# A change to a kernel

A Trainium2 kernel in raw Bass. Each change is traced through the code before it is run; then its result is given, and at the end why.

## The inputs

From the reference program:

~~~python
kernel_name = 'mk_adj_resnorm_d2_adj_r2_9dc927'
~~~

The reference program's inputs, by name, type and shape:

~~~text
x: float32 [4096, 128]
adj: float32 [4096, 4096]
L0_gnn_gat_W: float32 [3, 128, 128]
L0_gnn_gat_a: float32 [3, 256, 1]
L0_gnn_edge_Wih: float32 [384, 128]
L0_gnn_edge_Whh: float32 [384, 128]
L0_gnn_edge_bih: float32 [384]
L0_gnn_edge_bhh: float32 [384]
L0_gnn_node_Wih: float32 [384, 128]
L0_gnn_node_Whh: float32 [384, 128]
L0_gnn_node_bih: float32 [384]
L0_gnn_node_bhh: float32 [384]
L1_gnn_W: float32 [128, 128]
~~~

## The kernel

This version passes the check below. Parts that the changes do not touch are left out, as marked.

~~~python
from contextlib import ExitStack
import numpy as np
import concourse.bass as bass
from concourse import mybir
from concourse.alu_op_type import AluOpType as ALU
F32 = mybir.dt.float32
F32R = mybir.dt.float32r
BF16 = mybir.dt.bfloat16
I32 = mybir.dt.int32
ACT = mybir.ActivationFunctionType
AX_X = mybir.AxisListType.X
P = 128
N = 4096
H = 128
HEADS = 3
TILES = N // P
CHUNK = 512
CHUNKS = N // CHUNK
ROWS = CHUNK // P
GROUP = 4
GROUPS = TILES // GROUP
# ... lines 22 to 38 left out
def wait(engine, semaphore, count):
    if not isinstance(count, int) or count > 0:
        engine.wait_ge(semaphore, count)
# ... lines 42 to 45 left out
def score_phase(nc, io, dram, x_rows):
    with ExitStack() as stack:
# ... lines 48 to 60 left out
        adj_t = sbuf("p0_adj_t", [P, RING, ROWS, GROUP, P])
        high = sbuf("p0_high", [P, RING, ROWS, GROUP, P], F32R)
        low = sbuf("p0_low", [P, 2, ROWS, GROUP, P], F32R)
        signs = sbuf("p0_signs", [P, RING, ROWS, GROUP, P], BF16)
        negative = sbuf("p0_negative", [P, 2, ROWS, GROUP, P], BF16)
        diag = sbuf("p0_diag", [P, 2, CHUNK])
        diag_x = sbuf("p0_diag_x", [P, CHUNK])
        sums = sbuf("p0_sums", [P, 2, CHUNK])
        terms = sbuf("p0_terms", [P, 2, CHUNK])
        raw = sbuf("p0_raw", [SCORES, 2, CHUNK])
        scores = sbuf("p0_scores", [SCORES, 2, CHUNK])
        most = sbuf("p0_most", [1, CHUNK])
        flag = sbuf("p0_flag", [1, 1], I32)
        ps_sums = [psum(f"p0_ps_sums{i}", [P, CHUNK]) for i in range(2)]
        ps_masks = [psum(f"p0_ps_masks{i}", [P, CHUNK]) for i in range(2)]
        ps_scores = psum("p0_ps_scores", [P, CHUNK])
        ps_setup = psum("p0_ps_setup", [P, CHUNK])
        ps_diag = [psum(f"p0_ps_diag{i}", [P, CHUNK]) for i in range(2)]
# ... lines 79 to 109 left out
        def _(sync):
# ... lines 111 to 115 left out
            def load_chunk(c):
                for g in range(GROUPS):
                    slot = g % RING
                    wait(sync, parts_ready, GROUPS * c + g - RING + 1)
                    sync.dma_start(
                        adj_t[:, slot],
                        io["adj_t"][bass.ds(c * ROWS, ROWS), :, g * GROUP:(g + 1) * GROUP, :]
                        .rearrange("j p c r -> p j c r")).then_inc(in_adj[slot], 16)
            load_chunk(0)
            with sync.Fori(1, CHUNKS) as c:
                load_chunk(c)
# ... lines 127 to 130 left out
        def _(act):
            def load_diag(c, half):
                act.dma_start(diag[:, half], io["diag_row"][:, bass.ds(c * CHUNK, CHUNK)]
                              .broadcast_to([P, CHUNK])).then_inc(in_diag[half], 16)
# ... lines 135 to 138 left out
            def store(c, half, last):
                act.wait_ge(sums_ready, c + 1)
                act.dma_start(dram["sums"][:, bass.ds(c * CHUNK, CHUNK)], sums[:, half]) \
                   .then_inc(out_sums[half], 16)
                act.wait_ge(scores_ready, c + 1)
                act.dma_start(dram["scores"][:, bass.ds(c * CHUNK, CHUNK)], scores[:, half]) \
                   .then_inc(out_scores[half], 16)
                if not last:
                    load_diag(c + 2, half)
            def chunk(c, half, former, last):
                for g in range(GROUPS):
# ... lines 150 to 154 left out
                    if former and g == 5:
                        raw_scores(c - 1, 1 - half)
                    if former and g == 7:
                        store(c - 1, 1 - half, last)
# ... lines 159 to 170 left out
            with act.Fori(2, CHUNKS // 2 - 1) as i:
                chunk(2 * i, 0, True, False)
                chunk(2 * i + 1, 1, True, False)
            chunk(CHUNKS - 2, 0, True, False)
            chunk(CHUNKS - 1, 1, True, True)
            raw_scores(CHUNKS - 1, 1)
            store(CHUNKS - 1, 1, True)
            for half in range(2):
                act.wait_ge(out_sums[half], 16 * CHUNKS // 2)
                act.wait_ge(out_scores[half], 16 * CHUNKS // 2)
        @block.vector
        def _(dve):
# ... lines 183 to 223 left out
            def neighbour_sums(c, half, i):
                nc.vector.tensor_tensor(diag_x[:], diag[:, half], x_cols[:, bass.ds(c * CHUNK, CHUNK)],
# ... lines 226 to 240 left out
            def chunk(c, half, i, former):
                d, d_half, d_i = c - 1, 1 - half, i if half else i - 1
                for g in range(GROUPS):
# ... lines 244 to 251 left out
                    if former and g == 1:
                        diag_scores(d, d_half, d_i)
                    if former and g == 2:
                        mask_sums(d, d_half)
                    if former and g == 3:
                        neighbour_sums(d, d_half, d_i)
                    if former and g == 4:
                        count_negative(d, d_half)
                    if former and g == 6:
                        final_scores(d, d_half, d_i)
# ... lines 262 to 265 left out
            with dve.Fori(2, CHUNKS // 2) as i:
                chunk(2 * i, 0, i, True)
                chunk(2 * i + 1, 1, i, True)
            c, i = CHUNKS - 1, CHUNKS // 2 - 1
# ... lines 270 to 274 left out
            dve.wait_ge(most_ready, CHUNKS)
            nc.vector.tensor_reduce(flag[:], most[:], AX_X, ALU.max).then_inc(flag_ready, 1)
        @block.tensor
        def _(pe):
# ... lines 279 to 296 left out
            def chunk(c, half, former):
                wait(pe, sums_ready, c - 1)
                wait(pe, terms_ready, c - 1)
                nc.tensor.matmul(ps_diag[half][:], wa_placed[:], x_cols[:, bass.ds(c * CHUNK, CHUNK)],
                                 start=True, stop=True).then_inc(diag_summed, 1)
                for g in range(GROUPS):
                    slot = g % RING
                    pe.wait_ge(parts_ready, GROUPS * c + g + 1)
                    for k in range(GROUP):
                        t = g * GROUP + k
# ... lines 307 to 316 left out
                    if former and g == 2:
# ... lines 318 to 320 left out
            with pe.Fori(1, CHUNKS // 2) as i:
                chunk(2 * i, 0, True)
                chunk(2 * i + 1, 1, True)
            score_sum(CHUNKS - 1, 1)
def attention_phase(nc, io, dram, x_rows):
    with ExitStack() as stack:
# ... lines 327 to 343 left out
        with ExitStack() as plain:
# ... lines 345 to 349 left out
            any_weighted = place("p1_any_weighted", [P, 2, GROUP, P])
# ... lines 351 to 355 left out
        adj_t = sbuf("p1_adj_t", [P, RING, GROUP, P])
        weighted = sbuf("p1_weighted", [P, 2, GROUP, HEADS, P])
        ps_att = [psum(f"p1_ps_att{i}", [P, GROUP, HEADS, P]) for i in range(2)]
        ps_gathered = psum("p1_ps_gathered", [P, CHUNK])
        ps_support = psum("p1_ps_support", [P, CHUNK])
# ... lines 361 to 394 left out
        def _(sync):
            def load_any(t):
                wait(sync, weighted_ready, HEADS * GROUPS * t)
                sync.dma_start(any_rows[:], io["adj"][bass.ds(t * P, P), :]).then_inc(in_any_rows, 16)
                sync.dma_start(any_adj_t[:], io["adj_t"][bass.ds(t, 1)].rearrange("j p c r -> p (j c) r")) \
# ... lines 400 to 405 left out
            def load_quarter(t, q):
                wait(sync, rows_summed, QUARTERS * (t - 1) + q + 1)
                wait(sync, quarter_masked, QUARTERS * (t - 1) + q + 1)
                sync.dma_start(stage[:, q], io["adj"][bass.ds(t * P, P), q * QUARTER:(q + 1) * QUARTER]) \
                    .then_inc(in_stage[q], 16)
            def load_turned(t, g):
                slot = g % RING
                wait(sync, weighted_ready, GROUPS * t + g - RING + 1)
                sync.dma_start(
                    adj_t[:, slot],
                    io["adj_t"][bass.ds(t, 1), :, g * GROUP:(g + 1) * GROUP, :]
# ... lines 417 to 433 left out
            with sync.If(negative > 0):
# ... lines 435 to 440 left out
                with sync.Fori(1, TILES) as t:
                    load_any(t)
            with sync.Else():
# ... lines 444 to 447 left out
                with sync.Fori(1, TILES - 3) as t:
# ... lines 449 to 452 left out
        def _(pool):
# ... lines 454 to 456 left out
            def mask_tile(t, slot):
# ... lines 458 to 463 left out
                own = absent[:, slot, bass.ds(t * P, P)]
# ... lines 465 to 482 left out
            with pool.If(negative > 0):
                add_heads(0)
                with pool.Fori(1, TILES) as t:
                    add_heads(t)
            with pool.Else():
# ... lines 488 to 491 left out
                with pool.Fori(1, TILES // 2 - 1) as i:
# ... lines 493 to 496 left out
        def _(act):
            def sum_rows(t, q):
                act.wait_ge(in_stage[q], 16 * (t + 1))
                wait(act, rows_summed, QUARTERS * t + q)
                nc.scalar.activation(spare[:], stage[:, q], ACT.Copy,
                                     accum_out=row_parts[:, q, bass.ds(t, 1)]).then_inc(rows_summed, 1)
# ... lines 503 to 527 left out
            def store_support(t, slot, i):
# ... lines 529 to 533 left out
                act.dma_start(dram["support"][:, bass.ds(t * P, P)], support_t[:, slot]) \
# ... lines 535 to 551 left out
            with act.If(negative > 0):
# ... lines 553 to 557 left out
                with act.Fori(1, TILES) as t:
# ... lines 559 to 562 left out
            with act.Else():
# ... lines 564 to 570 left out
                with act.Fori(1, TILES // 2 - 1) as i:
# ... lines 572 to 581 left out
        def _(dve):
# ... lines 583 to 596 left out
            def weigh(t, g):
# ... lines 598 to 603 left out
                nc.vector.tensor_tensor(weighted[:, g % 2], ps_att[g % 2][:],
                                        tile.unsqueeze(2).broadcast_to([P, GROUP, HEADS, P]), ALU.mult) \
                  .then_inc(weighted_ready, 1)
            def invert(t, slot, former=1):
                dve.wait_ge(att_ready, HEADS * (t + 1))
                wait(dve, by_head_ready, t - former)
# ... lines 610 to 614 left out
            def mask_any(t):
# ... lines 616 to 619 left out
                settled(0, nc.vector.tensor_reduce(row_parts[:, 0, bass.ds(t, 1)], any_rows[:], AX_X, ALU.add))
                own = any_rows[:, bass.ds(t * P, P)]
                settled(1, nc.vector.tensor_tensor(own, own, any_off_diag[:], ALU.mult))
                for h in range(HEADS):
# ... lines 624 to 639 left out
                    for g in range(GROUPS):
# ... lines 641 to 643 left out
                        nc.vector.tensor_tensor(any_weighted[:, g % 2], ps_att[g % 2][:, :, 0, :],
                                                any_adj_t[:, g * GROUP:(g + 1) * GROUP], ALU.mult) \
                          .then_inc(weighted_ready, 1)
                invert(t, 0, former=0)
# ... lines 648 to 663 left out
            with dve.If(negative > 0):
# ... lines 665 to 668 left out
                with dve.Fori(1, TILES) as t:
                    mask_any(t)
            with dve.Else():
# ... lines 672 to 690 left out
                with dve.Fori(1, TILES // 2 - 1) as i:
# ... lines 692 to 694 left out
        def _(pe):
            pe.wait_ge(in_const, 32)
            def turn(t, slot, g):
# ... lines 698 to 701 left out
                for k in range(GROUP):
                    c = g * GROUP + k
# ... lines 704 to 707 left out
            def gather(t, g):
# ... lines 709 to 711 left out
                for k in range(GROUP):
                    c = g * GROUP + k
# ... lines 714 to 728 left out
            def any_tile(t):
                for h in range(HEADS):
# ... lines 731 to 733 left out
                    for g in range(GROUPS):
                        m = GROUPS * (HEADS * t + h) + g
                        wait(pe, weighted_ready, m - 1)
                        for k in range(GROUP):
                            c = g * GROUP + k
# ... lines 739 to 742 left out
                        for k in range(GROUP):
                            c = g * GROUP + k
# ... lines 745 to 766 left out
            with pe.If(negative > 0):
                any_tile(0)
                with pe.Fori(1, TILES) as t:
                    any_tile(t)
            with pe.Else():
                turn(0, 0, 0)
                pair(0, True, False)
                with pe.Fori(1, TILES // 2 - 1) as i:
# ... lines 775 to 778 left out
def update_phase(nc, io, dram, x_rows, out):
    with ExitStack() as stack:
# ... lines 781 to 805 left out
        adj_t = sbuf("p3_adj_t", [P, RING, ROWS, GROUP, P])
        low = sbuf("p3_low", [P, RING, ROWS, GROUP, P], F32R)
        with ExitStack() as cells:
            place, _, _ = memory(nc, cells)
            support = place("p2_support", [H, 2, CELLS, CHUNK])
            state = place("p2_state", [H, 2, CHUNK])
            reset = place("p2_reset", [H, CHUNK])
            update = place("p2_update", [H, CHUNK])
            half_state = place("p2_half_state", [H, CHUNK])
            gated = place("p2_gated", [H, CHUNK])
            pre = place("p2_pre", [H, CHUNK])
            new = place("p2_new", [H, CHUNK])
            change = place("p2_change", [H, CHUNK])
            scaled = place("p2_scaled", [H, CHUNK])
            cell_out = place("p2_cell_out", [H, CELLS, CHUNK])
            both = place("p2_both", [H, CHUNK])
        high = sbuf("p3_high", [P, RING, ROWS, GROUP, P], F32R)
        gathered = sbuf("p3_gathered", [H, CHUNK])
        relu = sbuf("p3_relu", [P, ROWS, H])
        second = sbuf("p3_second", [P, ROWS, H])
        second_stats = sbuf("p3_stats", [P, ROWS, nc.vector.BN_STATS_DIM])
        second_moments = sbuf("p3_moments", [P, ROWS, 2])
        second_variance = sbuf("p3_variance", [P, ROWS])
        root = sbuf("p3_root", [P, ROWS])
        second_inverse = sbuf("p3_inverse", [P, ROWS])
        result = sbuf("p3_result", [P, 2, ROWS, H])
        gates = [[psum(f"p2_gate{c}{g}", [P, CHUNK]) for g in range(4)] for c in range(CELLS)]
        turned = gates[1][0]
        ps_gathered = gates[0][0:2]
        ps_out = [bank[:].rearrange("p (j h) -> p j h", j=ROWS) for bank in gates[0][2:4]]
        in_const = semaphore("p2_in_const")
        in_chunk = [semaphore(f"p2_in_chunk{i}") for i in range(2)]
        bias_step = semaphore("p2_bias_step")
        bias_ready = semaphore("p2_bias_ready")
        gates_summed = semaphore("p2_gates_summed")
        act_gates = semaphore("p2_act_gates")
        gated_ready = semaphore("p2_gated_ready")
        pre_ready = semaphore("p2_pre_ready")
        new_ready = semaphore("p2_new_ready")
        change_ready = semaphore("p2_change_ready")
        scaled_ready = semaphore("p2_scaled_ready")
        cell_ready = semaphore("p2_cell_ready")
        both_ready = semaphore("p2_both_ready")
        both_turned = semaphore("p2_both_turned")
        mixed_ready = semaphore("p2_mixed_ready")
        stats_ready = semaphore("p2_stats_ready")
        moments_ready = semaphore("p2_moments_ready")
        end_step = semaphore("p2_end_step")
        roots_ready = semaphore("p2_roots_ready")
        inverse_ready = semaphore("p2_inverse_ready")
        normed = semaphore("p2_normed")
        scaled_high_ready = semaphore("p3_scaled_high_ready")
        scaled_low_ready = semaphore("p3_scaled_low_ready")
        in_w1 = semaphore("p3_in_w1")
        in_adj = [semaphore(f"p3_in_adj{i}") for i in range(RING)]
        high_ready = semaphore("p3_high_ready")
        low_ready = semaphore("p3_low_ready")
        group_done = semaphore("p3_group_done")
        own_ready = semaphore("p3_own_ready")
        chunk_done = semaphore("p3_chunk_done")
        gathered_ready = semaphore("p3_gathered_ready")
        out_summed = semaphore("p3_out_summed")
        relu_ready = semaphore("p3_relu_ready")
        second_ready = semaphore("p3_second_ready")
        second_stats_ready = semaphore("p3_stats_ready")
        second_moments_ready = semaphore("p3_moments_ready")
        variance_ready = semaphore("p3_variance_ready")
        root_ready = semaphore("p3_root_ready")
        second_inverse_ready = semaphore("p3_inverse_ready")
        result_ready = semaphore("p3_result_ready")
        out_done = [semaphore(f"p3_out_done{i}") for i in range(2)]
        passed = semaphore("p2_passed")
        block = stack.enter_context(nc.Block())
        @block.sync
        def _(sync):
            for c, cell in enumerate(("edge", "node")):
                sync.dma_start(w_in[:, c], io[f"{cell}_w_in"]).then_inc(in_const, 16)
                sync.dma_start(w_state[:, c], io[f"{cell}_w_state"]).then_inc(in_const, 16)
                sync.dma_start(bias_in[:, c], io[f"{cell}_bias_in"]).then_inc(in_const, 16)
                sync.dma_start(bias_state[:, c], io[f"{cell}_bias_state"]).then_inc(in_const, 16)
            sync.dma_start(identity[:], io["identity"]).then_inc(in_const, 16)
            sync.dma_start(diag[:], io["diag_cols"]).then_inc(in_const, 16)
            sync.dma_start(row_parts[:], dram["row_parts"]).then_inc(in_const, 16)
            def pair(i):
                for half in range(2):
                    c = 2 * i + half
                    wait(sync, cell_ready, 2 * (c - 1))
                    wait(sync, gates_summed, 2 * (c - 1))
                    wait(sync, change_ready, 2 * (c - 1))
                    at = bass.ds(c * CHUNK, CHUNK)
                    sync.dma_start(support[:, half, 0], dram["sums"][:, at]).then_inc(in_chunk[half], 16)
                    sync.dma_start(support[:, half, 1], dram["support"][:, at]).then_inc(in_chunk[half], 16)
                    sync.dma_start(state[:, half], io["x_cols"][:, at]).then_inc(in_chunk[half], 16)
            pair(0)
# ... lines 900 to 906 stand in the diff
                    sync.dma_start(
# ... lines 908 to 916 stand in the diff
                pool.wait_ge(new_ready, n + 1)
                wait(pool, scaled_ready, n)
                nc.gpsimd.tensor_tensor(change[:], state[:, half], new[:], ALU.subtract) \
                  .then_inc(change_ready, 1)
            def pair(i):
                for half in range(2):
                    for k in range(CELLS):
                        cell(CELLS * (2 * i + half) + k, half)
                    c = 2 * i + half
                    pool.wait_ge(cell_ready, CELLS * (c + 1))
                    wait(pool, both_turned, c)
                    nc.gpsimd.tensor_tensor(both[:], cell_out[:, 0], cell_out[:, 1], ALU.add) \
                      .then_inc(both_ready, 1)
            pool.wait_ge(in_chunk[0], 48)
            pool.wait_ge(in_chunk[1], 48)
            pair(0)
            with pool.Fori(1, CHUNKS // 2) as i:
                for half in range(2):
                    pool.wait_ge(in_chunk[half], 48 * (i + 1))
                pair(i)
            def own_rows(c):
                wait(pool, chunk_done, c)
                at = bass.ds(c * ROWS, ROWS)
                nc.gpsimd.tensor_tensor(own[:], scaled_high[:, at, :].bitcast(F32),
                                        scaled_low[:, at, :].bitcast(F32), ALU.add).then_inc(own_ready, 1)
            pool.wait_ge(scaled_low_ready, TILES)
            own_rows(0)
            with pool.Fori(1, CHUNKS) as c:
                own_rows(c)
        @block.scalar
        def _(act):
            act.wait_ge(bias_ready, 1)
            def cell(n, k):
                ps = gates[k]
                act.wait_ge(gates_summed, n + 1)
                wait(act, gated_ready, n)
                wait(act, scaled_ready, n)
                nc.scalar.activation(reset[:], ps[0][:], ACT.Tanh, bias=bias_half[:, k, 0:1], scale=0.5)
                nc.scalar.activation(half_state[:], ps[3][:], ACT.Identity,
                                     bias=bias_state_half[:, k, 2:3], scale=0.5)
                nc.scalar.activation(update[:], ps[1][:], ACT.Tanh, bias=bias_half[:, k, 1:2], scale=0.5) \
                  .then_inc(act_gates, 1)
                act.wait_ge(pre_ready, n + 1)
                wait(act, change_ready, n)
                wait(act, cell_ready, n)
                nc.scalar.activation(new[:], pre[:], ACT.Tanh, bias=bias_in[:, k, 2:3]) \
                  .then_inc(new_ready, 1)
            for k in range(CELLS):
                cell(k, k)
            with act.Fori(1, CHUNKS) as c:
                for k in range(CELLS):
                    cell(CELLS * c + k, k)
            act.wait_ge(end_step, 5)
            nc.scalar.activation(roots[:, 0], variance[:], ACT.Sqrt)
            nc.scalar.activation(roots[:, 1], row_sum[:, 2], ACT.Sqrt).then_inc(roots_ready, 1)
            def scale_rows(g):
                for t in range(g * GROUP, (g + 1) * GROUP):
                    act.wait_ge(normed, t + 1)
                    nc.scalar.activation(scaled_high[:, t], mixed[:, t], ACT.Copy,
                                         scale=inverse[:, 1, t:t + 1]).then_inc(scaled_high_ready, 1)
            def gather_end(c, half):
                act.wait_ge(chunk_done, c + 1)
                wait(act, out_summed, c)
                nc.scalar.copy(gathered[:], ps_gathered[half][:]).then_inc(gathered_ready, 1)
            def positive(c, half):
                act.wait_ge(out_summed, c + 1)
                wait(act, second_ready, c)
                for j in range(ROWS):
                    last = nc.scalar.activation(relu[:, j], ps_out[half][:, j], ACT.Relu,
                                                scale=inverse[:, 1, bass.ds(c * ROWS + j, 1)])
                last.then_inc(relu_ready, 1)
# ... lines 988 to 997 stand in the diff
                    slot, n = g % RING, GROUPS * c + g
                    if not former:
                        scale_rows(g)
                    act.wait_ge(in_adj[slot], 16 * (GROUPS // RING * c + g // RING + 1))
                    wait(act, group_done, n - RING + 1)
# ... lines 1003 to 1014 stand in the diff
            with act.Fori(1, CHUNKS // 2) as i:
                chunk(2 * i, 0, True)
                chunk(2 * i + 1, 1, True)
# ... lines 1018 to 1026 stand in the diff
            nc.vector.tensor_tensor(bias_sum[:], bias_in[:], bias_state[:], ALU.add).then_inc(bias_step, 1)
            nc.vector.tensor_scalar(bias_state_half[:], bias_state[:], 0.5, None, ALU.mult)
            dve.wait_ge(bias_step, 1)
            nc.vector.tensor_scalar(bias_half[:], bias_sum[:], 0.5, None, ALU.mult).then_inc(bias_ready, 1)
            def gate(n, k):
                ps = gates[k]
                dve.wait_ge(act_gates, n + 1)
                nc.vector.scalar_tensor_tensor(gated[:], reset[:], 1.0, half_state[:], ALU.add, ALU.mult) \
                  .then_inc(gated_ready, 1)
                dve.wait_ge(gated_ready, n + 1)
                wait(dve, new_ready, n)
                nc.vector.tensor_tensor(pre[:], ps[2][:], gated[:], ALU.add).then_inc(pre_ready, 1)
            def blend(c, n, k):
                dve.wait_ge(change_ready, n + 1)
                nc.vector.scalar_tensor_tensor(scaled[:], update[:], 1.0, change[:], ALU.add, ALU.mult) \
                  .then_inc(scaled_ready, 1)
                dve.wait_ge(scaled_ready, n + 1)
                wait(dve, both_ready, c)
                nc.vector.scalar_tensor_tensor(cell_out[:, k], scaled[:], 0.5, new[:], ALU.mult, ALU.add) \
                  .then_inc(cell_ready, 1)
            def mix(c):
                dve.wait_ge(both_turned, c + 1)
                for j in range(ROWS):
                    last = nc.vector.scalar_tensor_tensor(
                        mixed[:, bass.ds(c * ROWS + j, 1), :].rearrange("p j h -> p (j h)"),
                        turned[:, j * P:(j + 1) * P], diag[:, bass.ds(c * ROWS + j, 1)],
                        x_rows[:, bass.ds(c * ROWS + j, 1), :].rearrange("p j h -> p (j h)"),
                        ALU.mult, ALU.add)
                last.then_inc(mixed_ready, 1)
            def row_stats(c):
                wait_apart(dve, mixed_ready, c + 1, passed)
                for j in range(ROWS):
                    last = nc.vector.bn_stats(
                        stats[:, bass.ds(c * ROWS + j, 1), :].rearrange("p j s -> p (j s)"),
                        mixed[:, bass.ds(c * ROWS + j, 1), :].rearrange("p j h -> p (j h)"))
                last.then_inc(stats_ready, 1)
            def chunk(c, former):
                n = CELLS * c
                gate(n, 0)
                if former:
                    mix(c - 1)
                blend(c, n, 0)
                if former:
                    row_stats(c - 1)
                gate(n + 1, 1)
                blend(c, n + 1, 1)
            chunk(0, False)
            with dve.Fori(1, CHUNKS) as c:
                chunk(c, True)
            mix(CHUNKS - 1)
            row_stats(CHUNKS - 1)
            dve.wait_ge(stats_ready, CHUNKS)
            for t in range(TILES):
                last = nc.vector.bn_aggr(moments[:, t], stats[:, t])
            last.then_inc(moments_ready, 1)
            dve.wait_ge(moments_ready, 1)
            nc.vector.tensor_scalar(variance[:], moments[:, :, 1], EPS, None, ALU.add).then_inc(end_step, 1)
            for k in range(2):
                nc.vector.tensor_tensor(row_sum[:, k], row_parts[:, 2 * k], row_parts[:, 2 * k + 1], ALU.add) \
                  .then_inc(end_step, 1)
            dve.wait_ge(end_step, 3)
            nc.vector.tensor_tensor(row_sum[:, 0], row_sum[:, 0], row_sum[:, 1], ALU.add).then_inc(end_step, 1)
            dve.wait_ge(end_step, 4)
            nc.vector.tensor_scalar(row_sum[:, 2], row_sum[:, 0], 1.0, None, ALU.add).then_inc(end_step, 1)
# ... lines 1091 to 1108 stand in the diff
                for j in range(ROWS):
                    last = nc.vector.bn_stats(second_stats[:, j], second[:, j])
                last.then_inc(second_stats_ready, 1)
                wait_apart(dve, second_stats_ready, c + 1, passed)
                for j in range(ROWS):
                    last = nc.vector.bn_aggr(second_moments[:, j], second_stats[:, j])
                last.then_inc(second_moments_ready, 1)
                dve.wait_ge(second_moments_ready, c + 1)
                wait(dve, root_ready, c)
                nc.vector.tensor_scalar(second_variance[:], second_moments[:, :, 1], EPS, None, ALU.add) \
                  .then_inc(variance_ready, 1)
            def second_norm(c, half, i):
                dve.wait_ge(root_ready, c + 1)
                nc.vector.reciprocal(second_inverse[:], root[:]).then_inc(second_inverse_ready, 1)
                dve.wait_ge(second_inverse_ready, c + 1)
                wait(dve, out_done[half], 16 * i)
                for j in range(ROWS):
                    last = nc.vector.tensor_scalar(
                        result[:, half, j], second[:, j], second_moments[:, j, 0:1],
                        second_inverse[:, j:j + 1], ALU.subtract, ALU.mult)
                last.then_inc(result_ready, 1)
            def second_chunk(c, half, i, former):
                d, d_half, d_i = c - 1, 1 - half, i if half else i - 1
# ... lines 1132 to 1146 stand in the diff
            second_chunk(3, 1, 1, True)
            with dve.Fori(2, CHUNKS // 2) as i:
                second_chunk(2 * i, 0, i, True)
                second_chunk(2 * i + 1, 1, i, True)
            second_mix(CHUNKS - 1)
            second_norm(CHUNKS - 1, 1, CHUNKS // 2 - 1)
        @block.tensor
        def _(pe):
            pe.wait_ge(in_const, 16 * 11)
            def banks_free(n):
                wait(pe, pre_ready, n - 1)
                wait(pe, act_gates, n - 1)
            def gate_sum(k, g, s, x):
                ps = gates[k]
                nc.tensor.matmul(ps[g][:], w_in[:, k, g], s, start=True, stop=False)
                return nc.tensor.matmul(ps[g][:], w_state[:, k, g], x, start=False, stop=True)
            def new_sums(k, s, x):
                nc.tensor.matmul(gates[k][2][:], w_in[:, k, 2], s, start=True, stop=True)
                return nc.tensor.matmul(gates[k][3][:], w_state[:, k, 2], x, start=True, stop=True)
            def turn(c):
                pe.wait_ge(both_ready, c + 1)
                for j in range(ROWS):
                    last = nc.tensor.transpose(turned[:, j * P:(j + 1) * P], both[:, j * P:(j + 1) * P],
                                               identity[:])
                last.then_inc(both_turned, 1)
            def chunk(c, half, i, former):
                pe.wait_ge(in_chunk[half], 48 * (i + 1))
                x = state[:, half]
                n = CELLS * c
                banks_free(n)
                gate_sum(0, 0, support[:, half, 0], x)
                gate_sum(0, 1, support[:, half, 0], x)
                new_sums(0, support[:, half, 0], x).then_inc(gates_summed, 1)
                banks_free(n + 1)
                gate_sum(1, 1, support[:, half, 1], x)
                new_sums(1, support[:, half, 1], x)
                if former:
                    turn(c - 1)
                    pe.wait_ge(mixed_ready, c)
                gate_sum(1, 0, support[:, half, 1], x).then_inc(gates_summed, 1)
            chunk(0, 0, 0, False)
            chunk(1, 1, 0, True)
            with pe.Fori(1, CHUNKS // 2) as i:
                chunk(2 * i, 0, i, True)
                chunk(2 * i + 1, 1, i, True)
            pe.wait_ge(act_gates, CELLS * CHUNKS)
            turn(CHUNKS - 1)
            def rows_out(c, half):
                pe.wait_ge(gathered_ready, c + 1)
                wait(pe, relu_ready, c - 1)
                for j in range(ROWS):
                    last = nc.tensor.matmul(ps_out[half][:, j], gathered[:, j * P:(j + 1) * P], w1[:],
                                            start=True, stop=True)
                last.then_inc(out_summed, 1)
            def second_chunk(c, half, former):
                wait(pe, gathered_ready, c - 1)
                for g in range(GROUPS):
                    if not former:
                        pe.wait_ge(scaled_low_ready, GROUP * (g + 1))
                    pe.wait_ge(low_ready, GROUPS * c + g + 1)
                    for k in range(GROUP):
                        t = g * GROUP + k
                        adj_high, adj_low = high[:, g % RING, :, k, :], low[:, g % RING, :, k, :]
                        bank = ps_gathered[half][:]
                        nc.tensor.matmul(bank, scaled_high[:, t, :], adj_high, start=t == 0, stop=False)
                        nc.tensor.matmul(bank, scaled_high[:, t, :], adj_low, start=False, stop=False)
                        last = nc.tensor.matmul(bank, scaled_low[:, t, :], adj_high, start=False, stop=False)
                    last.then_inc(group_done, 1)
                    if former and g == 1:
                        rows_out(c - 1, 1 - half)
                pe.wait_ge(own_ready, c + 1)
                for j in range(ROWS):
                    last = nc.tensor.matmul(ps_gathered[half][:, j * P:(j + 1) * P], own[:, j], identity[:],
                                            start=False, stop=j == ROWS - 1)
                last.then_inc(chunk_done, 1)
            pe.wait_ge(in_w1, 16)
            second_chunk(0, 0, False)
            second_chunk(1, 1, True)
            with pe.Fori(1, CHUNKS // 2) as i:
                second_chunk(2 * i, 0, True)
                second_chunk(2 * i + 1, 1, True)
            rows_out(CHUNKS - 1, 1)
# ... lines 1229 to 1294 left out
~~~

## The check

Each version is built for the chip and then run in the instruction-level simulator with its race detector on. The run must end, and the outputs must be finite and agree with the reference within bounds. A version can fail by a data race, a semaphore race, a deadlock, NaN or inf, wrong values, a read of memory that it has not written, or a refusal by the build. The simulator fills memory that was never written with NaN and refuses most reads of bytes that still belong to an earlier tile. The race detector takes semaphore waits and drains, with what follows from them, as order. Queue order serves between TensorE's matmuls and transposes, except in the row-tile case below; on another engine it does not order a compute instruction's write after an earlier compute instruction's read, whatever the distance. It also counts as data races, when nothing orders them, two engines on one PSUM bank and 32-partition quadrant, reads included; two matmuls from different row tiles of one tiling mode into one bank and quadrant; and two Pool instructions in which different Q7 cores both read or both write the same 16 partitions, the cores being counted from each operand's start partition. A wait on an engine's compute instruction covers its earlier compute instructions. Most reads of SBUF or PSUM bytes last written under another tensor's name are refused, padding included.

## Change 1, to the kernel above

~~~diff
--- before.py
+++ after.py
@@ -900,7 +900,11 @@
             with sync.Fori(1, CHUNKS // 2) as i:
                 pair(i)
             sync.dma_start(w1[:], io["w1_t"]).then_inc(in_w1, 16)
-            def load_chunk(c):
+            def store(c, half):
+                sync.wait_ge(result_ready, c + 1)
+                sync.dma_start(out[bass.ds(c * CHUNK, CHUNK), :].rearrange("(j p) h -> p j h", p=P),
+                               result[:, half]).then_inc(out_done[half], 16)
+            def load_chunk(c, half, stores):
                 for g in range(GROUPS):
                     slot = g % RING
                     wait(sync, low_ready, GROUPS * c + g - RING + 1)
@@ -908,9 +912,17 @@
                         adj_t[:, slot],
                         io["adj_t"][bass.ds(c * ROWS, ROWS), :, g * GROUP:(g + 1) * GROUP, :]
                         .rearrange("j p c r -> p j c r")).then_inc(in_adj[slot], 16)
-            load_chunk(0)
-            with sync.Fori(1, CHUNKS) as c:
-                load_chunk(c)
+                    if stores and g == 4:
+                        store(c - 2, half)
+            load_chunk(0, 0, False)
+            load_chunk(1, 1, False)
+            with sync.Fori(1, CHUNKS // 2) as i:
+                load_chunk(2 * i, 0, True)
+                load_chunk(2 * i + 1, 1, True)
+            store(CHUNKS - 2, 0)
+            store(CHUNKS - 1, 1)
+            for half in range(2):
+                sync.wait_ge(out_done[half], 16 * CHUNKS // 2)
         @block.gpsimd
         def _(pool):
             def cell(n, half):
@@ -988,10 +1000,6 @@
             def second_root(c):
                 act.wait_ge(variance_ready, c + 1)
                 nc.scalar.activation(root[:], second_variance[:], ACT.Sqrt).then_inc(root_ready, 1)
-            def store(c, half):
-                act.wait_ge(result_ready, c + 1)
-                act.dma_start(out[bass.ds(c * CHUNK, CHUNK), :].rearrange("(j p) h -> p j h", p=P),
-                              result[:, half]).then_inc(out_done[half], 16)
             def chunk(c, half, former):
                 d, d_half = c - 1, 1 - half
                 for g in range(GROUPS):
@@ -1003,12 +1011,10 @@
                     nc.scalar.copy(high[:, slot], adj_t[:, slot]).then_inc(high_ready, 1)
                     if former and g == 1:
                         gather_end(d, d_half)
-                    if former and g == 3:
+                    if former and g == 4:
                         positive(d, d_half)
-                    if former and g == 5:
+                    if former and g == 7:
                         second_root(d)
-                    if former and g == 7:
-                        store(d, d_half)
             act.wait_ge(inverse_ready, 1)
             chunk(0, 0, False)
             chunk(1, 1, True)
@@ -1018,9 +1024,6 @@
             gather_end(CHUNKS - 1, 1)
             positive(CHUNKS - 1, 1)
             second_root(CHUNKS - 1)
-            store(CHUNKS - 1, 1)
-            for half in range(2):
-                act.wait_ge(out_done[half], 16 * CHUNKS // 2)
         @block.vector
         def _(dve):
             dve.wait_ge(in_const, 16 * 11)
@@ -1091,18 +1094,21 @@
             dve.wait_ge(roots_ready, 1)
             nc.vector.reciprocal(inverse[:], roots[:]).then_inc(inverse_ready, 1)
             dve.wait_ge(inverse_ready, 1)
+            def rows_of(g):
+                return range(g * GROUP, (g + 1) * GROUP)
             def norm_rows(g):
-                rows = range(g * GROUP, (g + 1) * GROUP)
-                for t in rows:
+                for t in rows_of(g):
                     nc.vector.tensor_scalar(mixed[:, t], mixed[:, t], moments[:, t, 0:1],
                                             inverse[:, 0, t:t + 1], ALU.subtract, ALU.mult).then_inc(normed, 1)
-                for t in rows:
+            def scaled_rest(g):
+                for t in rows_of(g):
                     dve.wait_ge(scaled_high_ready, t + 1)
                     nc.vector.scalar_tensor_tensor(scaled_low[:, t], mixed[:, t], inverse[:, 1, t:t + 1],
                                                    scaled_high[:, t].bitcast(F32), ALU.mult, ALU.subtract) \
                       .then_inc(scaled_low_ready, 1)
             def second_mix(c):
                 dve.wait_ge(relu_ready, c + 1)
+                wait(dve, result_ready, c)
                 nc.vector.tensor_tensor(second[:], relu[:], mixed[:, bass.ds(c * ROWS, ROWS), :], ALU.add) \
                   .then_inc(second_ready, 1)
                 dve.wait_ge(second_ready, c + 1)
@@ -1132,15 +1138,18 @@
                 for g in range(GROUPS):
                     slot, n = g % RING, GROUPS * c + g
                     if not former:
-                        norm_rows(g)
+                        if g < GROUPS - 1:
+                            norm_rows(g + 1)
+                        scaled_rest(g)
                     dve.wait_ge(high_ready, n + 1)
                     wait(dve, group_done, n - RING + 1)
                     nc.vector.tensor_tensor(low[:, slot], adj_t[:, slot], high[:, slot].bitcast(F32),
                                             ALU.subtract).then_inc(low_ready, 1)
-                    if former and g == 4:
+                    if former and g == 5:
                         second_mix(d)
-                    if former and g == 6:
+                    if former and g == 7:
                         second_norm(d, d_half, d_i)
+            norm_rows(0)
             second_chunk(0, 0, 0, False)
             second_chunk(1, 1, 0, True)
             second_chunk(2, 0, 1, True)
~~~

### Trace

1. Hunks in order.
   - Sync: `store(c, half)` arrives. `load_chunk(c, half, stores)` calls `store(c - 2, half)` after the load of g = 4. The loop becomes two peeled chunks and pairs, with two tail stores and the final `out_done` waits. Touches `result`, `out`, `result_ready`, `out_done`, `in_adj`, `low_ready`.
   - Scalar: `store` is removed, with its `result_ready` wait. `positive` moves from g 3 to 4, `second_root` from g 5 to 7, and the tail store and waits go.
   - Vector: `norm_rows` is split into `norm_rows` and `scaled_rest`. `second_mix` gains `wait(dve, result_ready, c)`.
   - Vector loop: `norm_rows(g + 1)` runs one group ahead, with `norm_rows(0)` first. `second_mix` moves from g 4 to 5, `second_norm` from g 6 to 7.

2. Sync loop coverage. Loads run chunks 0, 1, then i = 1..3 gives 2..7, so all 8. Stores inside are c - 2 = 0..5, then 6 and 7 at the tail. Halves: `load_chunk(2 * i, 0, True)` stores the even chunk 2i - 2 from half 0, and the odd one takes half 1. `second_norm(d, d_half, ...)` writes even d to half 0, since d_half = 1 - half with d = c - 1. The halves agree. Rows are ds((c-2)*512, 512), at most 3584 to 4096, in bounds.

3. Can sync now block a load that the store itself depends on? In `load_chunk(c)`, `store(c - 2)` waits for `result_ready` >= c - 1, raised by `second_norm(c - 2)` in DVE chunk c - 1 at g = 7. That needs loads through chunk c - 1, g = 7, all issued before `load_chunk(c)` began. For c = 2 the wait is 1, raised in chunk 1. For c = 7 it is 6, raised in chunk 6. At the tail it is 7 (chunk 7, whose loads are issued) and 8 (after the loop). No cycle through this wait.

4. `wait(dve, out_done[half], 16 * i)` for d = 2 needs store 0, issued in `load_chunk(2)`, while DVE is in chunk 3. For d = 6, i = 3, it needs stores 0, 2, 4; the last sits in `load_chunk(6)`, and DVE is in chunk 7. For d = 7 it needs store 5, in `load_chunk(7)`. The load at g = 4 before each store waits only on `low_ready` of earlier groups of that chunk or before, which DVE reaches before the norm that waits. RING's value is left out, but a ring of 1 to 8 slots keeps this order.

5. Are two stores on one `out_done[half]` ever in flight together? Store d + 2 waits for `result_ready` d + 3, whose `second_norm(d + 2)` first waited for the full count of store d. So the count 16 * i is met only by complete DMAs, the full increment the Trainium skill demands for landed data. Sync ends on 16 * 8 // 2 = 64, four stores per half.

6. ACT and DVE positions in a former chunk c, d = c - 1. ACT after high g1 runs `gather_end(d)`, which needs `chunk_done` c, from PE's previous chunk. PE after group 1 runs `rows_out(d)` on `gathered_ready`. ACT after high g4 runs `positive(d)`, needing `out_summed` c. DVE after low g5 runs `second_mix(d)`, needing `relu_ready` c; high g5 follows `positive` on ACT, so relu is already issued. ACT high g7 needs `group_done` 8c + 7 - RING + 1; with two slots that is group 5, fed by low g5, issued before `second_mix`. With one slot it would be group 6, whose low g6 follows `second_mix`, which needs nothing later from ACT. Then `second_root(d)` needs `variance_ready` c, issued at DVE g5. DVE after low g7 runs `second_norm(d)` needing `root_ready` c. Every wait points backward; no deadlock.

7. The removed wait: what rested on ACT's `act.wait_ge(result_ready, c + 1)`? It ordered DVE's rewriting of `second` through the later `relu_ready`. Does `second_mix(c)` now overwrite `second` while `second_norm(c - 1)` still reads it? Queue order on DVE does not order that. The line `wait(dve, result_ready, c)` before the add requires `second_norm(c - 1)` complete: count 1 for c = 1, 7 for c = 7, and constant 0 is skipped for c = 0. The same wait covers `second_moments` (rewritten by `bn_aggr`, read by the former norm) and `second_inverse` (rewritten by the next reciprocal).

8. `root`: ACT writes it for c after `variance_ready` c + 1, and that increment comes after the reciprocal of c - 1 in DVE's stream, itself covered by the `result_ready` wait. `second_variance`: `wait(dve, root_ready, c)` stands before its rewrite. `second_stats`: the former `bn_aggr` was awaited through `second_moments_ready`.

9. `relu`: `positive(c)` waits for `second_ready` c, so the former add has read it. PSUM: `rows_out(c)` waits for `relu_ready` c - 1, meaning `positive(c - 2)` left the same `ps_out` bank. PE in chunk c uses `ps_gathered[half]` while ACT reads `ps_out[1 - half]`, separate tensors in `gates[0]`. The later `positive` does not loosen these.

10. Chunk 0 on DVE: `norm_rows(0)`, then g = 0: `norm_rows(1)`, `scaled_rest(0)`; g = 6: `norm_rows(7)`, `scaled_rest(6)`; g = 7: only `scaled_rest(7)`. Each tile is normed once, in order 0..31, so ACT's `normed` >= t + 1 still means tile t. Is the same-engine read of `mixed[:, t]` in `scaled_rest` ordered after its write? It waits for `scaled_high_ready` t + 1, and ACT raised that after `normed` t + 1. The interleaved `norm_rows(g + 1)` touches other tiles. PE's `scaled_low_ready` 4(g + 1) counts in tile order.

11. The first norm reads `inverse` and `moments`: `dve.wait_ge(inverse_ready, 1)` and `moments_ready` stand above it, and `bn_stats` reads of `mixed` are closed by `stats_ready`. Between there and `norm_rows(0)` only definitions appear in what is printed.

12. DMA into `adj_t`: `low_ready` still covers both readers, as low waits for `high_ready`. `result` is written by DVE under its own name before sync reads, by `sync.wait_ge(result_ready, c + 1)`. `high` sits in space reused from the cells; ACT still passes `inverse_ready` first, and DVE writes `result` long after. `wait_apart`'s body is left out; its calls are unchanged in number.

13. Operands: the store is a plain SBUF to DRAM copy on an HWDGE queue, legal from SP by the Trainium skill's DMA rules. No tile is added. `rows_of` and `store` are defined before use.

14. Weighing: no fault found. The riskiest new access is `second_mix`'s overwrite of `second` after the ACT wait vanished, closed by `wait(dve, result_ready, c)`. The next is sync's mixed loads and stores, closed by the c - 2 lag. The forecast is that it passes.

Verdict before the run: it passes the check (chance of passing: 91 in 100).

### Result

The version passed the check.

## Why change 1 passed

A near version failed with a data race:

~~~text
RaceCondition: Single-core race (core 0)
WRITE(p3_second) without proper synchronization with prior op READ(p3_second) which is DVE instruction #1706, but this WRITE is only synchronized with DVE instructions through #1705.
[cut]
~~~

From that version to this one:

~~~diff
--- before.py
+++ after.py
@@ -1109,4 +1109,5 @@
             def second_mix(c):
                 dve.wait_ge(relu_ready, c + 1)
+                wait(dve, result_ready, c)
                 nc.vector.tensor_tensor(second[:], relu[:], mixed[:, bass.ds(c * ROWS, ROWS), :], ALU.add) \
                   .then_inc(second_ready, 1)
~~~

The easiest place to break is the reuse of `second`: `second_norm` of the previous chunk reads it, then `second_mix` overwrites it. DVE queue order does not settle a write after a read; the check states that rule.

`wait(dve, result_ready, c)` closes it: the count c comes from the last `tensor_scalar` of `second_norm(c - 1)`, and a wait on an engine's compute instruction covers its earlier compute instructions.

The near version lacks only that line, and its message names a WRITE of `p3_second` against READ #1706, synchronised through #1705. The message does not name the pair. Likely it is the tail: `second_mix(CHUNKS - 1)` follows `second_norm(CHUNKS - 2)`. Inside the loop another chain already orders the two. PE passes `low_ready` of the next chunk's groups before `rows_out`, then come `out_summed` and `relu_ready`. The last chunk has no next `low`. #1705 is likely the reciprocal, awaited through `second_inverse_ready`, and #1706 the first `tensor_scalar`.

In the kernel before the change two things protected the tail. ACT's `store` waited on `result_ready` before `positive(CHUNKS - 1)`. And the norm stood at g 6, so the `low` of g 7, which PE awaits, came after it. The change takes both away.

On a chip. No chip run of this version is shown, and a pass in the simulator leaves that open.

The trace in hindsight. The forecast was right, and step 7 decided it: it asked whether `second` is overwritten while the norm still reads it and closed that with `wait(dve, result_ready, c)`. Step 7 is incomplete: it credits ACT's removed wait alone, and does not note that moving the norm from g 6 to g 7 also dropped the cover of the g 7 `low`, nor that the tail is where the line is likely needed. Step 6 left RING open because its value is not printed and tried one and two slots. Step 12 rested on left-out memory placement and on `wait_apart`, whose body is not printed. The pass settles deadlock and the sync queue's mixed loads and stores in the simulator.

To carry over. When a store with its wait moves to another engine and a consumer moves past the last awaited instruction of a loop body, check the peeled tail for a write after a read on the same engine.
